# A change to a kernel

A Trainium2 kernel in Tile for eight cores. Each change is traced through the code before it is run; then its result is given, and at the end why.

## The inputs

From the reference program:

~~~python
kernel_name = 'mk_seq_preln_d1_jaxref_r8_404764'
~~~

The reference program's inputs, by name, type and shape, before any split over the cores:

~~~text
L0_attn_hidden_states: bfloat16 [2, 2048, 128]
L0_attn_rel_pos: bfloat16 [1]
L0_attn_Wq: bfloat16 [128, 128]
L0_attn_Wk: bfloat16 [128, 128]
L0_attn_Wv: bfloat16 [128, 128]
L0_attn_Wo: bfloat16 [128, 128]
L0_ffn_Wg: bfloat16 [128, 8]
L0_ffn_W1: bfloat16 [8, 128, 256]
L0_ffn_W2: bfloat16 [8, 256, 128]
~~~

## The kernel

This version passes the check below.

~~~python
import numpy as np
import ml_dtypes
import concourse.bass as bass
from concourse import mybir
from concourse.masks import make_identity
N_HEADS = 8
SEG = 512
NT = 4
EPS = 1e-5
A = mybir.AluOpType
F = mybir.ActivationFunctionType
AX = mybir.AxisListType
BF = mybir.dt.bfloat16
FP = mybir.dt.float32
def input_shard_spec():
    return {"L0_attn_hidden_states": ("core_a", ("core_b", "hbm"), None)}
def _tables():
    gamma = 1.0 - np.exp2(-5.0 - np.arange(N_HEADS, dtype=np.float64))
    i = np.arange(32)
    diff = i[None, :] - i[:, None]
    amask = np.zeros((128, 4, 2, 32))
    for g in range(4):
        for par in range(2):
            blk = np.where(diff >= 0, 0.25 * gamma[2 * g + par] ** diff, 0.0)
            amask[:, g, par, :] = np.tile(blk, (4, 1))
    gh = np.repeat(gamma, 16)
    t = np.arange(SEG)
    kdec = gh[None, None, :] ** (-(128 * np.arange(NT)[None, :, None] + np.arange(128)[:, None, None] + 1.0))
    qdec = 0.25 * gh[:, None] ** (t[None, :] + 1.0)
    par_row = (np.arange(128) // 16) % 2
    smask = (par_row[:, None] == (np.arange(32) // 16)[None, :]).astype(np.float64)
    kt_ = np.concatenate([kdec.reshape(128, -1), smask], axis=1)
    qt_ = np.concatenate([qdec, amask.reshape(128, -1)], axis=1)
    coef = np.zeros((8, 128, 8, 128))
    for p in range(8):
        for r in range(8):
            if r // 4 == p // 4 and r < p:
                coef[p, np.arange(128), r, np.arange(128)] = gh ** (SEG * (p - r))
    return [a.astype(ml_dtypes.bfloat16) for a in (kt_, qt_, coef.reshape(8, 128, 1024))]
def kernel(tc, ins, outs):
    nc = tc.nc
    x = ins["L0_attn_hidden_states"]
    out = outs[0]
    kt_np, qt_np, ct_np = _tables()
    ktab = nc.inline_tensor(kt_np)
    qtab = nc.inline_tensor(qt_np)
    ctab = nc.inline_tensor(ct_np)
    groups = [list(range(8))]
    V, S, G, T = nc.vector, nc.scalar, nc.gpsimd, nc.tensor
    E = mybir.EngineType
    with tc.sbuf_pool(name="sb", bufs=1) as sb, tc.psum_pool(name="ps", bufs=2) as ps, tc.manual_schedule(
            engines={E.PE, E.DVE, E.Activation, E.Pool, E.SP}):
        def bank(tag, dt=FP):
            return ps.tile([128, 512], dt, name="bank" + tag, tag=tag, bufs=4 if tag == "A" else 2)
        xb = sb.tile([128, NT, 128], BF, name="xb")
        nc.sync.dma_start(out=xb[:], in_=x[0].rearrange("(n p) d -> p n d", p=128))
        wr = sb.tile([128, 3, 128], BF, name="wr")
        nc.scalar.dma_start(out=wr[:, 1, :], in_=ins["L0_attn_Wk"][:, :])
        nc.sync.dma_start(out=wr[:, 2, :], in_=ins["L0_attn_Wv"][:, :])
        kta = sb.tile([128, 544], BF, name="kta")
        nc.sync.dma_start(out=kta[:], in_=ktab[:, :])
        kdec = kta[:, 0:512].rearrange("p (n d) -> p n d", n=NT)
        smask = kta[:, 512:544]
        nc.sync.dma_start(out=wr[:, 0, :], in_=ins["L0_attn_Wq"][:, :])
        qta = sb.tile([128, 768], BF, name="qta")
        nc.sync.dma_start(out=qta[:], in_=qtab[:, :])
        qdec = qta[:, 0:512]
        amask = qta[:, 512:768].rearrange("p (g c) -> p g c", g=4)
        wo = sb.tile([128, 128], BF, name="wo")
        nc.sync.dma_start(out=wo[:], in_=ins["L0_attn_Wo"][:, :])
        pid = nc.sync.partition_id()
        diag = sb.tile([128, 8, 128], BF, name="diag")
        nc.sync.dma_start(out=diag[:].rearrange("p r m -> p (r m)"),
                          in_=ctab[bass.ds(pid, 1), :, :].rearrange("o p r -> p (o r)"))
        wg = sb.tile([128, 8], BF, name="wg")
        nc.sync.dma_start(out=wg[:], in_=ins["L0_ffn_Wg"][:, :])
        w1 = sb.tile([128, 8, 128, 2], BF, name="w1")
        w2 = sb.tile([128, 8, 2, 128], BF, name="w2")
        nc.sync.dma_start(out=w1[:].rearrange("p e q k -> p e (q k)"), in_=ins["L0_ffn_W1"].rearrange("e d h -> d e h"))
        nc.sync.dma_start(out=w2[:].rearrange("p e k d -> p e (k d)"),
                          in_=ins["L0_ffn_W2"].rearrange("e (p k) d -> p e (k d)", k=2))
        S.preload_act_table_set("natural_log_exp_and_others")
        idb = sb.tile([128, 128], BF, name="idb")
        make_identity(nc, idb[:])
        ones = sb.tile([128, 1], BF, name="ones")
        G.memset(ones[:], 1.0 / 128)
        epsc = sb.tile([128, 1], FP, name="epsc")
        G.memset(epsc[:], EPS)
        wsb = sb.tile([128, 5, 128], BF, name="wsb")
        G.memset(wsb[:, 0:2, :], 0.0)
        v2 = sb.tile([128, NT, 2, 128], BF, name="v2")
        V.memset(v2[:], 0.0)
        cmat = sb.tile([128, 128], BF, name="cmat")
        V.tensor_scalar(cmat[:], idb[:], -1.0 / 128, None, op0=A.add)
        st = sb.tile([128, NT, 6], FP, name="st")
        mv = sb.tile([128, NT, 2], FP, name="mv")
        ve = sb.tile([128, NT], FP, name="ve")
        rs2 = sb.tile([128, NT], FP, name="rs2")
        lnv = sb.tile([128, NT], FP, name="lnv")
        rs1 = sb.tile([128, NT], FP, name="rs1")
        std = sb.tile([128, NT], FP, name="std")
        nms = sb.tile([128, NT], FP, name="nms")
        xt = sb.tile([128, 512], BF, name="xt")
        for h in range(2):
            b = bank("A", BF)
            for k in range(2):
                T.transpose(b[:, k * 128:(k + 1) * 128], xb[:, 2 * h + k, :], idb[:])
            S.copy(xt[:, 256 * h:256 * h + 256], b[:, 0:256])
        wp = bank("B")
        T.matmul(wp[:, 0:256], cmat[:], wr[:, 1:3, :].rearrange("p a b -> p (a b)"), start=True, stop=True)
        S.copy(wsb[:, 2:4, :].rearrange("p a b -> p (a b)"), wp[:, 0:256])
        def stats(h):
            hs = slice(2 * h, 2 * h + 2)
            for n in (2 * h, 2 * h + 1):
                V.bn_stats(st[:, n, :], xb[:, n, :])
            for n in (2 * h, 2 * h + 1):
                V.bn_aggr(mv[:, n, :], st[:, n, :])
            V.tensor_scalar(ve[:, hs], mv[:, hs, 1], EPS, None, op0=A.add)
            V.reciprocal(rs2[:, hs], ve[:, hs])
        stats(0)
        stats(1)
        kd = sb.tile([128, NT, 128], BF, name="kd")
        for h in range(2):
            kb = bank("A")
            vb = bank("C")
            for k in range(2):
                n = 2 * h + k
                T.matmul(kb[:, k * 128:k * 128 + 128], xt[:, n * 128:n * 128 + 128], wsb[:, 2, :], start=True, stop=True)
                T.matmul(vb[:, k * 128:k * 128 + 128], xt[:, n * 128:n * 128 + 128], wsb[:, 3, :], start=True, stop=True)
            V.tensor_tensor(kd[:, 2 * h:2 * h + 2, :], kb[:, 0:256].rearrange("p (n d) -> p n d", n=2),
                            kdec[:, 2 * h:2 * h + 2, :], op=A.mult)
            for k in range(2):
                n = 2 * h + k
                o = v2[:, n, :, :].rearrange("p a b -> p (a b)")
                for par in range(2):
                    S.activation(v2[:, n, par, :].rearrange("p (g r e) -> p g r e", g=4, r=2)[:, :, par, :],
                                 vb[:, k * 128:k * 128 + 128].rearrange("p (g r e) -> p g r e", g=4, r=2)[:, :, par, :],
                                 F.Copy, scale=rs2[:, n:n + 1])
        wqp = bank("B")
        T.matmul(wqp[:, 0:128], cmat[:], wr[:, 0, :], start=True, stop=True)
        S.copy(wsb[:, 4, :], wqp[:, 0:128])
        for par in range(2):
            G.tensor_copy(wsb[:, par, :].rearrange("p (g r e) -> p g r e", g=4, r=2)[:, :, par, :],
                          wsb[:, 4, :].rearrange("p (g r e) -> p g r e", g=4, r=2)[:, :, par, :])
        kt = sb.tile([128, 512], BF, name="kt")
        ktb = bank("B")
        T.matmul(ktb[:], wsb[:, 2, :], xt[:], start=True, stop=True)
        V.tensor_copy(kt[:], ktb[:])
        def vfull(n, g, rows):
            return v2[rows, n, :, :].rearrange("p a b -> p (a b)").rearrange("p (k e) -> p k e", e=16)[:, 2 * g:2 * g + 10:9, :]
        full = slice(0, 128)
        cgs = [slice(32 * g, 32 * g + 32) for g in range(4)]
        s4 = bank("A")
        for n in range(NT):
            for g in range(4):
                T.matmul(s4[cgs[g], 0:32], kd[:, n, cgs[g]], vfull(n, g, full), start=(n == 0), stop=(n == NT - 1),
                         tile_position=(0, 32 * g))
        lst = sb.tile([128, 32], BF, name="lst")
        V.tensor_tensor(lst[:], s4[:, 0:32], smask, op=A.mult)
        allst = sb.tile([128, 8, 32], BF, name="allst")
        with tc.collective(replica_groups=groups, shared_outs=[allst[:]], sems=1) as cc:
            (recv,) = cc.sems
            inc = cc.remote_dma_broadcast_einops(allst[:], lst[:], remote_sem=recv, repeat="R p f -> S p R f")
            cc.wait_inc(recv, inc, acquire=[allst[:]])
        q2 = sb.tile([128, 2, 512], BF, name="q2")
        for par in range(2):
            b = bank("B" if par == 0 else "C")
            T.matmul(b[:], wsb[:, par, :], xt[:], start=True, stop=True)
            S.copy(q2[:, par, :], b[:])
        q = sb.tile([128, 512], BF, name="q")
        G.tensor_tensor(q[:], q2[:, 0, :], q2[:, 1, :], op=A.add)
        S.activation(lnv[:], ve[:], F.Ln)
        S.activation(rs1[:], lnv[:], F.Exp, scale=-0.5)
        S.activation(std[:], lnv[:], F.Exp, scale=0.5)
        sx = bank("C")
        sy = bank("B")
        for m in range(3):
            for n in range(m + 1):
                for g in range(4):
                    T.matmul(sx[cgs[g], 32 * m:32 * m + 32], kd[:, n, cgs[g]], vfull(n, g, full), start=(n == 0),
                             stop=(n == m), tile_position=(0, 32 * g))
        for n in range(NT):
            for g in range(4):
                r = slice(0, 64)
                T.matmul(sx[cgs[g], 96 + 32 * n:128 + 32 * n], kd[r, n, cgs[g]], vfull(n, g, r), start=True, stop=True,
                         tile_position=(0, 32 * g))
        for n in range(NT):
            for r0, dst, o in ((0, sx, 224), (64, sy, 0)):
                for g in range(4):
                    r = slice(r0, r0 + 32)
                    T.matmul(dst[cgs[g], o + 32 * n:o + 32 * n + 32], kd[r, n, cgs[g]], vfull(n, g, r), start=True,
                             stop=True, tile_position=(r0, 32 * g))
        ssb = sb.tile([128, 15, 32], BF, name="ssb")
        V.tensor_tensor(ssb[:, 0:11, :], sx[:, 0:352].rearrange("p (m c) -> p m c", c=32),
                        smask.unsqueeze(1).to_broadcast([128, 11, 32]), op=A.mult)
        V.tensor_tensor(ssb[:, 11:15, :], sy[:, 0:128].rearrange("p (m c) -> p m c", c=32),
                        smask.unsqueeze(1).to_broadcast([128, 4, 32]), op=A.mult)
        ab = [bank("A") for _ in range(4)]
        for g in range(4):
            for n in range(NT):
                for c in range(4):
                    t0 = n * 128 + c * 32
                    T.matmul(ab[g][32 * c:32 * c + 32, n * 64:n * 64 + 64],
                             kt[32 * g:32 * g + 32, t0:t0 + 32], q2[32 * g:32 * g + 32, :, t0:t0 + 32],
                             start=True, stop=True, tile_position=(32 * g, 32 * c))
        att = sb.tile([128, 4, NT, 2, 32], BF, name="att")
        for g in range(4):
            V.tensor_tensor(att[:, g].rearrange("p n a i -> p n (a i)"),
                            ab[g][:, 0:256].rearrange("p (n c) -> p n c", n=NT),
                            amask[:, g, :].unsqueeze(1).to_broadcast([128, NT, 64]), op=A.mult)
        wst = sb.tile([128, 1, 6], FP, name="wst")
        wmv = sb.tile([128, 2], FP, name="wmv")
        V.bn_stats(wst[:, 0, :], wo[:])
        V.bn_aggr(wmv[:], wst[:, 0, :])
        V.scalar_tensor_tensor(nms[:], mv[:, :, 0], -1.0, std[:], op0=A.mult, op1=A.mult)
        woc = sb.tile([128, 128], BF, name="woc")
        G.tensor_scalar(woc[:], wo[:], wmv[:, 0:1], None, op0=A.subtract)
        xs = sb.tile([128, NT, 128], FP, name="xs")
        xh = sb.tile([128, NT, 128], BF, name="xh")
        xl = sb.tile([128, NT, 128], BF, name="xl")
        for n in range(NT):
            S.activation(xs[:, n, :], xb[:, n, :], F.Identity, scale=std[:, n:n + 1], bias=nms[:, n:n + 1])
        for h in range(2):
            hs = slice(2 * h, 2 * h + 2)
            G.tensor_copy(xh[:, hs, :], xs[:, hs, :])
            G.tensor_tensor(xl[:, hs, :], xs[:, hs, :], xh[:, hs, :], op=A.subtract)
        ob = [bank(t) for t in "BBCC"]
        for g in range(4):
            for n in range(NT):
                for par in range(2):
                    for c in range(4):
                        r = cgs[c]
                        T.matmul(ob[c][cgs[g], 32 * n:32 * n + 32],
                                 v2[r, n, par, 32 * g:32 * g + 32], att[r, g, n, par, :],
                                 start=(par == 0), stop=(par == 1), tile_position=(32 * c, 32 * g))
        oa = sb.tile([128, NT, 4, 32], BF, name="oa")
        for c in range(4):
            S.copy(oa[:, :, c, :], ob[c][:, 0:128].rearrange("p (n i) -> p n i", n=NT))
        ib = bank("A")
        def inter(lo, hi, w, first=False, last=False):
            for g in range(4):
                T.matmul(ib[cgs[g], lo:hi], w[cgs[g], :], q[cgs[g], lo:hi], start=first, stop=last,
                         tile_position=(32 * g, 32 * g))
        for n in range(NT):
            b0 = n * 128
            if n:
                inter(b0, b0 + 128, ssb[:, n - 1, :])
            inter(b0 + 64, b0 + 128, ssb[:, 3 + n, :], first=(n == 0))
            inter(b0 + 32, b0 + 64, ssb[:, 7 + n, :])
            inter(b0 + 96, b0 + 128, ssb[:, 11 + n, :])
        sip = bank("A")
        for r in range(8):
            T.matmul(sip[:, 0:32], diag[:, r, :], allst[:, r, :], start=(r == 0), stop=(r == 7))
        sin = sb.tile([128, 32], BF, name="sin")
        V.tensor_copy(sin[:], sip[:, 0:32])
        inter(0, 32, sin[:])
        inter(32, 512, sin[:], last=True)
        oi = sb.tile([128, 512], BF, name="oi")
        for h in range(2):
            hs = slice(256 * h, 256 * h + 256)
            V.tensor_tensor(oi[:, hs], ib[:, hs], qdec[:, hs], op=A.mult)
        x2b = sb.tile([128, 2, 256], BF, name="x2b")
        x2l = sb.tile([128, 2, 256], BF, name="x2l")
        x2q = sb.tile([128, 2, 256], BF, name="x2q")
        x2p = []
        for h in range(2):
            hs = slice(256 * h, 256 * h + 256)
            b = bank("A")
            x2p.append(b)
            for k in range(2):
                for j, part in enumerate((xh, xl)):
                    T.matmul(b[:, k * 128:k * 128 + 128], part[:, 2 * h + k, :], idb[:], start=(k == 0 and j == 0), stop=False)
            T.matmul(b[:, 0:256], woc[:], oa[:, 2 * h:2 * h + 2, :, :].rearrange("p n c i -> p (n c i)"), start=False, stop=False)
            T.matmul(b[:, 0:256], woc[:], oi[:, hs], start=False, stop=True)
            S.copy(x2b[:, h, :], b[:, 0:256])
            V.scalar_tensor_tensor(x2l[:, h, :], b[:, 0:256], 1.0, x2b[:, h, :], op0=A.mult, op1=A.subtract)
            G.tensor_tensor(x2q[:, h, :], x2b[:, h, :], x2b[:, h, :], op=A.mult)
        ops = [bank("C"), bank("C")]
        cw = sb.tile([128, 2, 8, 2], FP, name="cw")
        def gate():
            gb = bank("B")
            for n in range(NT):
                h, k = n // 2, n % 2
                c = slice(k * 128, k * 128 + 128)
                T.matmul(gb[:, n * 8:n * 8 + 8], x2b[:, h, c], wg[:], start=True, stop=False)
                T.matmul(gb[:, n * 8:n * 8 + 8], x2l[:, h, c], wg[:], start=False, stop=True)
            for n in range(NT):
                h, k = n // 2, n % 2
                c = slice(k * 128, k * 128 + 128)
                T.matmul(gb[:, 32 + n:33 + n], x2q[:, h, c], ones[:], start=True, stop=True)
            t4 = [128, NT]
            t48 = [128, NT, 8]
            def tl(shape, name):
                return sb.tile(shape, FP, name=name)
            def bc(a):
                return a.unsqueeze(2).to_broadcast(t48)
            vv, l2, g2, r22, sr = [tl(t4, "g" + str(i)) for i in range(5)]
            V.tensor_tensor(vv[:], gb[:, 32:36], rs2[:], op=A.mult)
            S.activation(l2[:], vv[:], F.Ln, bias=epsc[:])
            S.activation(g2[:], l2[:], F.Exp, scale=-0.5)
            S.activation(r22[:], l2[:], F.Exp, scale=-1.0)
            V.tensor_tensor(sr[:], g2[:], rs1[:], op=A.mult)
            z, mx, zs, ex, sel, pm = [tl(t48, "h" + str(i)) for i in range(6)]
            V.tensor_tensor(z[:], gb[:, 0:32].rearrange("p (n e) -> p n e", e=8), bc(sr[:]), op=A.mult)
            for n in range(NT):
                V.max(mx[:, n, :], z[:, n, :])
            V.tensor_tensor(zs[:], z[:], mx[:, :, 0:1].to_broadcast(t48), op=A.subtract)
            S.activation(ex[:], zs[:], F.Exp)
            V.tensor_tensor(sel[:], z[:], mx[:, :, 1:2].to_broadcast(t48), op=A.is_ge)
            rr0 = tl(t4, "rr0")
            V.tensor_tensor(rr0[:], r22[:], rs1[:], op=A.mult)
            V.tensor_tensor(pm[:], ex[:], sel[:], op=A.mult)
            ssum, tsum, den, rd, rr = [tl(t4, "i" + str(i)) for i in range(5)]
            V.tensor_reduce(ssum[:], ex[:], axis=AX.X, op=A.add)
            V.tensor_reduce(tsum[:], pm[:], axis=AX.X, op=A.add)
            V.scalar_tensor_tensor(den[:], ssum[:], 1e-8, tsum[:], op0=A.mult, op1=A.add)
            V.reciprocal(rd[:], den[:])
            V.tensor_tensor(rr[:], rd[:], rr0[:], op=A.mult)
            V.tensor_tensor(cw[:].rearrange("p h e k -> p h k e"),
                            pm[:].rearrange("p (h k) e -> p h k e", h=2),
                            rr[:].rearrange("p (h k) -> p h k", h=2).unsqueeze(3).to_broadcast([128, 2, 2, 8]), op=A.mult)
        steps = [(h, e) for h in range(2) for e in range(8)]
        rsq = {}
        ybs = {}
        ycs = {}
        def s_w1(s):
            h, e = steps[s]
            hb = bank("A")
            for k in range(2):
                T.matmul(hb[:, k * 256:k * 256 + 256], w1[:, e, :, k], x2b[:, h, :], start=True, stop=True)
            r = sb.tile([128, 512], BF, name="r", tag="r", bufs=4)
            S.activation(r[:], hb[:], F.Relu)
            rsq[s] = r
        def s_sq(s):
            r2 = sb.tile([128, 512], BF, name="r2", tag="r2", bufs=4)
            eng = G if s % 16 in POOL_SQ else V
            eng.tensor_tensor(r2[:], rsq[s][:], rsq[s][:], op=A.mult)
            rsq[s] = r2
        def s_w2(s):
            h, e = steps[s]
            if e % 2 == 0:
                ybs[s // 2] = bank("B")
            yb = ybs[s // 2]
            for k in range(2):
                c0 = ((e % 2) * 2 + k) * 128
                for hh in range(2):
                    T.matmul(yb[:, c0:c0 + 128], rsq[s][:, hh * 256 + k * 128:hh * 256 + k * 128 + 128], w2[:, e, hh, :],
                             start=(hh == 0), stop=(hh == 1))
            if e % 2 == 1:
                yc = sb.tile([128, 4, 128], BF, name="yc", tag="yc", bufs=2)
                V.tensor_tensor(yc[:], yb[:].rearrange("p (a d) -> p a d", a=4),
                                cw[:, h, e - 1:e + 1, :].rearrange("p e k -> p (e k)").unsqueeze(2).to_broadcast([128, 4, 128]), op=A.mult)
                ycs[s // 2] = yc
        def s_sum(p):
            h, ep = p // 4, p % 4
            for de in range(2):
                T.matmul(ops[h][:, 0:256], idb[:], ycs[p][:, 2 * de:2 * de + 2, :].rearrange("p a d -> p (a d)"),
                         start=False, stop=(ep == 3 and de == 1))
        def s_attn(h):
            for k in range(2):
                n = 2 * h + k
                T.matmul(ops[h][:, k * 128:k * 128 + 128], oa[:, n].rearrange("p c i -> p (c i)"), wo[:], start=(k == 0), stop=False)
                T.matmul(ops[h][:, k * 128:k * 128 + 128], oi[:, n * 128:n * 128 + 128], wo[:], start=False, stop=False)
        def s_fin(h):
            fin = sb.tile([128, 2, 128], BF, name=f"fin{h}")
            for k in range(2):
                n = 2 * h + k
                V.scalar_tensor_tensor(fin[:, k, :], ops[h][:, k * 128:k * 128 + 128], rs1[:, n:n + 1], xb[:, n, :],
                                       op0=A.mult, op1=A.add)
            ev = sb.tile([128, 8, 256], BF, name=f"ev{h}")
            with tc.collective(replica_groups=groups, shared_outs=[ev[:]], sems=1) as cc:
                (recv,) = cc.sems
                inc = cc.remote_dma_broadcast_einops(ev[:], fin[:].rearrange("p a d -> p (a d)"), remote_sem=recv,
                                                     repeat="R p f -> S p R f")
                cc.wait_inc(recv, inc, acquire=[ev[:]])
            od = out.rearrange("b (s h n p) d -> h b s p n d", s=4, h=2, n=2, p=128)
            for b in range(2):
                for s in range(4):
                    nc.sync.dma_start(out=od[h, b, s], in_=ev[:, b * 4 + s, :].rearrange("p (n d) -> p n d", n=2))
        POOL_SQ = (0, 1, 4, 7, 10, 12)
        L1, L2, L3 = 1, 3, 5
        for t in range(16 + L3 + 1):
            if t < 16:
                s_w1(t)
            if t == 1:
                gate()
                s_attn(0)
                s_attn(1)
            if 0 <= t - L1 < 16:
                s_sq(t - L1)
            if 0 <= t - L2 < 16:
                s_w2(t - L2)
            if 0 <= t - L3 < 16 and (t - L3) % 2 == 1:
                s_sum((t - L3) // 2)
                if (t - L3) % 8 == 7:
                    s_fin((t - L3) // 8)
~~~

## The check

Each version is built for the chip and then run in the instruction-level simulator with its race detector on. The run must end, and the outputs must be finite and agree with the reference within bounds. A version can fail by a data race, a semaphore race, a deadlock, NaN or inf, wrong values, a read of memory that it has not written, or a refusal by the build. The simulator fills memory that was never written with NaN and refuses most reads of bytes that still belong to an earlier tile. Tile gives a tile its slot at its first write; tiles of one tag take their slots in the order in which the code first writes them, while other ready work may be reordered; a deadlock over slots is found when the kernel is built.

## Change 1, to the kernel above

~~~diff
--- before.py
+++ after.py
@@ -16,21 +16,22 @@
     return {"L0_attn_hidden_states": ("core_a", ("core_b", "hbm"), None)}
 def _tables():
     gamma = 1.0 - np.exp2(-5.0 - np.arange(N_HEADS, dtype=np.float64))
-    i = np.arange(32)
+    i = np.arange(64)
     diff = i[None, :] - i[:, None]
-    amask = np.zeros((128, 4, 2, 32))
+    amask = np.zeros((2, 64, 4, 64))
     for g in range(4):
         for par in range(2):
-            blk = np.where(diff >= 0, 0.25 * gamma[2 * g + par] ** diff, 0.0)
-            amask[:, g, par, :] = np.tile(blk, (4, 1))
+            amask[par, :, g, :] = np.where(diff >= 0, 0.25 * gamma[2 * g + par] ** np.maximum(diff, 0), 0.0)
     gh = np.repeat(gamma, 16)
     t = np.arange(SEG)
     kdec = gh[None, None, :] ** (-(128 * np.arange(NT)[None, :, None] + np.arange(128)[:, None, None] + 1.0))
     qdec = 0.25 * gh[:, None] ** (t[None, :] + 1.0)
     par_row = (np.arange(128) // 16) % 2
     smask = (par_row[:, None] == (np.arange(32) // 16)[None, :]).astype(np.float64)
+    head = np.arange(128) // 16
+    bmask = (head[:, None] == head[None, :]).astype(np.float64)
     kt_ = np.concatenate([kdec.reshape(128, -1), smask], axis=1)
-    qt_ = np.concatenate([qdec, amask.reshape(128, -1)], axis=1)
+    qt_ = np.concatenate([qdec, amask.reshape(128, -1), bmask], axis=1)
     coef = np.zeros((8, 128, 8, 128))
     for p in range(8):
         for r in range(8):
@@ -39,33 +40,38 @@
     return [a.astype(ml_dtypes.bfloat16) for a in (kt_, qt_, coef.reshape(8, 128, 1024))]
 def kernel(tc, ins, outs):
     nc = tc.nc
+    E = mybir.EngineType
+    with tc.sbuf_pool(name="sb", bufs=1) as sb, tc.psum_pool(name="ps", bufs=2) as ps, tc.manual_schedule(
+            engines={E.PE, E.DVE, E.Activation, E.Pool, E.SP}):
+        allst = sb.tile([128, 8, 32], BF, name="allst")
+        ev = [sb.tile([128, 8, 256], BF, name=f"ev{h}") for h in range(2)]
+        with tc.collective(replica_groups=[list(range(8))], shared_outs=[allst[:], ev[0][:], ev[1][:]], sems=3) as cc:
+            _body(tc, nc, ins, outs[0], sb, ps, cc, allst, ev)
+def _body(tc, nc, ins, out, sb, ps, cc, allst, ev):
     x = ins["L0_attn_hidden_states"]
-    out = outs[0]
     kt_np, qt_np, ct_np = _tables()
     ktab = nc.inline_tensor(kt_np)
     qtab = nc.inline_tensor(qt_np)
     ctab = nc.inline_tensor(ct_np)
-    groups = [list(range(8))]
     V, S, G, T = nc.vector, nc.scalar, nc.gpsimd, nc.tensor
-    E = mybir.EngineType
-    with tc.sbuf_pool(name="sb", bufs=1) as sb, tc.psum_pool(name="ps", bufs=2) as ps, tc.manual_schedule(
-            engines={E.PE, E.DVE, E.Activation, E.Pool, E.SP}):
+    if True:
         def bank(tag, dt=FP):
             return ps.tile([128, 512], dt, name="bank" + tag, tag=tag, bufs=4 if tag == "A" else 2)
         xb = sb.tile([128, NT, 128], BF, name="xb")
         nc.sync.dma_start(out=xb[:], in_=x[0].rearrange("(n p) d -> p n d", p=128))
         wr = sb.tile([128, 3, 128], BF, name="wr")
-        nc.scalar.dma_start(out=wr[:, 1, :], in_=ins["L0_attn_Wk"][:, :])
-        nc.sync.dma_start(out=wr[:, 2, :], in_=ins["L0_attn_Wv"][:, :])
+        nc.sync.dma_start(out=wr[:, 0, :], in_=ins["L0_attn_Wk"][:, :])
+        nc.sync.dma_start(out=wr[:, 1, :], in_=ins["L0_attn_Wv"][:, :])
         kta = sb.tile([128, 544], BF, name="kta")
         nc.sync.dma_start(out=kta[:], in_=ktab[:, :])
-        kdec = kta[:, 0:512].rearrange("p (n d) -> p n d", n=NT)
+        kdec = kta[:, 0:512]
         smask = kta[:, 512:544]
-        nc.sync.dma_start(out=wr[:, 0, :], in_=ins["L0_attn_Wq"][:, :])
-        qta = sb.tile([128, 768], BF, name="qta")
+        nc.sync.dma_start(out=wr[:, 2, :], in_=ins["L0_attn_Wq"][:, :])
+        qta = sb.tile([128, 896], BF, name="qta")
         nc.sync.dma_start(out=qta[:], in_=qtab[:, :])
         qdec = qta[:, 0:512]
         amask = qta[:, 512:768].rearrange("p (g c) -> p g c", g=4)
+        bmask = qta[:, 768:896]
         wo = sb.tile([128, 128], BF, name="wo")
         nc.sync.dma_start(out=wo[:], in_=ins["L0_attn_Wo"][:, :])
         pid = nc.sync.partition_id()
@@ -76,9 +82,15 @@
         nc.sync.dma_start(out=wg[:], in_=ins["L0_ffn_Wg"][:, :])
         w1 = sb.tile([128, 8, 128, 2], BF, name="w1")
         w2 = sb.tile([128, 8, 2, 128], BF, name="w2")
-        nc.sync.dma_start(out=w1[:].rearrange("p e q k -> p e (q k)"), in_=ins["L0_ffn_W1"].rearrange("e d h -> d e h"))
-        nc.sync.dma_start(out=w2[:].rearrange("p e k d -> p e (k d)"),
-                          in_=ins["L0_ffn_W2"].rearrange("e (p k) d -> p e (k d)", k=2))
+        w1f = w1[:].rearrange("p e q k -> p e (q k)")
+        w2f = w2[:].rearrange("p e k d -> p e (k d)")
+        w1d = ins["L0_ffn_W1"].rearrange("e d h -> d e h")
+        w2d = ins["L0_ffn_W2"].rearrange("e (p k) d -> p e (k d)", k=2)
+        def load(dst, src, q):
+            nc.sync.dma_start(out=dst[:, 2 * q:2 * q + 2, :], in_=src[:, 2 * q:2 * q + 2, :])
+        for q in range(4):
+            load(w1f, w1d, q)
+            load(w2f, w2d, q)
         S.preload_act_table_set("natural_log_exp_and_others")
         idb = sb.tile([128, 128], BF, name="idb")
         make_identity(nc, idb[:])
@@ -86,192 +98,141 @@
         G.memset(ones[:], 1.0 / 128)
         epsc = sb.tile([128, 1], FP, name="epsc")
         G.memset(epsc[:], EPS)
-        wsb = sb.tile([128, 5, 128], BF, name="wsb")
-        G.memset(wsb[:, 0:2, :], 0.0)
-        v2 = sb.tile([128, NT, 2, 128], BF, name="v2")
-        V.memset(v2[:], 0.0)
+        vd = sb.tile([128, 8, 128], BF, name="vd")
+        V.memset(vd[:], 0.0)
         cmat = sb.tile([128, 128], BF, name="cmat")
         V.tensor_scalar(cmat[:], idb[:], -1.0 / 128, None, op0=A.add)
         st = sb.tile([128, NT, 6], FP, name="st")
         mv = sb.tile([128, NT, 2], FP, name="mv")
-        ve = sb.tile([128, NT], FP, name="ve")
-        rs2 = sb.tile([128, NT], FP, name="rs2")
         lnv = sb.tile([128, NT], FP, name="lnv")
         rs1 = sb.tile([128, NT], FP, name="rs1")
-        std = sb.tile([128, NT], FP, name="std")
-        nms = sb.tile([128, NT], FP, name="nms")
+        xn = sb.tile([128, NT, 128], BF, name="xn")
+        xr = sb.tile([128, 512], BF, name="xr")
         xt = sb.tile([128, 512], BF, name="xt")
+        xrp = bank("B", BF)
+        for n in range(NT):
+            T.transpose(xrp[:, n * 128:(n + 1) * 128], xb[:, n, :], idb[:])
         for h in range(2):
-            b = bank("A", BF)
-            for k in range(2):
-                T.transpose(b[:, k * 128:(k + 1) * 128], xb[:, 2 * h + k, :], idb[:])
-            S.copy(xt[:, 256 * h:256 * h + 256], b[:, 0:256])
-        wp = bank("B")
-        T.matmul(wp[:, 0:256], cmat[:], wr[:, 1:3, :].rearrange("p a b -> p (a b)"), start=True, stop=True)
-        S.copy(wsb[:, 2:4, :].rearrange("p a b -> p (a b)"), wp[:, 0:256])
-        def stats(h):
             hs = slice(2 * h, 2 * h + 2)
             for n in (2 * h, 2 * h + 1):
                 V.bn_stats(st[:, n, :], xb[:, n, :])
             for n in (2 * h, 2 * h + 1):
                 V.bn_aggr(mv[:, n, :], st[:, n, :])
-            V.tensor_scalar(ve[:, hs], mv[:, hs, 1], EPS, None, op0=A.add)
-            V.reciprocal(rs2[:, hs], ve[:, hs])
-        stats(0)
-        stats(1)
-        kd = sb.tile([128, NT, 128], BF, name="kd")
+            S.activation(lnv[:, hs], mv[:, hs, 1], F.Ln, bias=epsc[:])
+            S.activation(rs1[:, hs], lnv[:, hs], F.Exp, scale=-0.5)
         for h in range(2):
-            kb = bank("A")
-            vb = bank("C")
+            b = bank("A", BF)
             for k in range(2):
                 n = 2 * h + k
-                T.matmul(kb[:, k * 128:k * 128 + 128], xt[:, n * 128:n * 128 + 128], wsb[:, 2, :], start=True, stop=True)
-                T.matmul(vb[:, k * 128:k * 128 + 128], xt[:, n * 128:n * 128 + 128], wsb[:, 3, :], start=True, stop=True)
-            V.tensor_tensor(kd[:, 2 * h:2 * h + 2, :], kb[:, 0:256].rearrange("p (n d) -> p n d", n=2),
-                            kdec[:, 2 * h:2 * h + 2, :], op=A.mult)
-            for k in range(2):
-                n = 2 * h + k
-                o = v2[:, n, :, :].rearrange("p a b -> p (a b)")
-                for par in range(2):
-                    S.activation(v2[:, n, par, :].rearrange("p (g r e) -> p g r e", g=4, r=2)[:, :, par, :],
-                                 vb[:, k * 128:k * 128 + 128].rearrange("p (g r e) -> p g r e", g=4, r=2)[:, :, par, :],
-                                 F.Copy, scale=rs2[:, n:n + 1])
-        wqp = bank("B")
-        T.matmul(wqp[:, 0:128], cmat[:], wr[:, 0, :], start=True, stop=True)
-        S.copy(wsb[:, 4, :], wqp[:, 0:128])
-        for par in range(2):
-            G.tensor_copy(wsb[:, par, :].rearrange("p (g r e) -> p g r e", g=4, r=2)[:, :, par, :],
-                          wsb[:, 4, :].rearrange("p (g r e) -> p g r e", g=4, r=2)[:, :, par, :])
-        kt = sb.tile([128, 512], BF, name="kt")
-        ktb = bank("B")
-        T.matmul(ktb[:], wsb[:, 2, :], xt[:], start=True, stop=True)
-        V.tensor_copy(kt[:], ktb[:])
-        def vfull(n, g, rows):
-            return v2[rows, n, :, :].rearrange("p a b -> p (a b)").rearrange("p (k e) -> p k e", e=16)[:, 2 * g:2 * g + 10:9, :]
-        full = slice(0, 128)
+                V.tensor_scalar(xn[:, n, :], xb[:, n, :], mv[:, n, 0:1], rs1[:, n:n + 1], op0=A.subtract, op1=A.mult)
+                T.transpose(b[:, k * 128:(k + 1) * 128], xn[:, n, :], idb[:])
+            S.copy(xt[:, 256 * h:256 * h + 256], b[:, 0:256])
+        pmask = sb.tile([128, 2], FP, name="pmask")
+        G.tensor_copy(pmask[:], smask[:, 0:32:16])
+        kd = sb.tile([128, NT, 128], BF, name="kd")
+        vn = sb.tile([128, NT, 128], BF, name="vn")
+        kb = bank("C")
+        vb = bank("C")
+        for n in range(NT):
+            ns = slice(n * 128, n * 128 + 128)
+            T.matmul(kb[:, ns], xt[:, ns], wr[:, 0, :], start=True, stop=True)
+            T.matmul(vb[:, ns], xt[:, ns], wr[:, 1, :], start=True, stop=True)
+        V.tensor_tensor(kd[:].rearrange("p n d -> p (n d)"), kb[:], kdec, op=A.mult)
+        S.copy(vn[:].rearrange("p n d -> p (n d)"), vb[:])
+        ktb = bank("A")
+        T.matmul(ktb[:], wr[:, 0, :], xt[:], start=True, stop=True)
+        kt2 = sb.tile([128, 8, 2, 64], BF, name="kt2")
+        S.activation(kt2[:, :, 0, :], ktb[:].rearrange("p (c j) -> p c j", c=8), F.Copy, scale=pmask[:, 0:1])
+        V.tensor_scalar(kt2[:, :, 1, :], ktb[:].rearrange("p (c j) -> p c j", c=8), pmask[:, 1:2], None, op0=A.mult)
         cgs = [slice(32 * g, 32 * g + 32) for g in range(4)]
+        qtb = bank("A")
         s4 = bank("A")
         for n in range(NT):
             for g in range(4):
-                T.matmul(s4[cgs[g], 0:32], kd[:, n, cgs[g]], vfull(n, g, full), start=(n == 0), stop=(n == NT - 1),
+                T.matmul(s4[cgs[g], 0:32], kd[:, n, cgs[g]], vn[:, n, cgs[g]], start=(n == 0), stop=(n == NT - 1),
                          tile_position=(0, 32 * g))
         lst = sb.tile([128, 32], BF, name="lst")
         V.tensor_tensor(lst[:], s4[:, 0:32], smask, op=A.mult)
-        allst = sb.tile([128, 8, 32], BF, name="allst")
-        with tc.collective(replica_groups=groups, shared_outs=[allst[:]], sems=1) as cc:
-            (recv,) = cc.sems
-            inc = cc.remote_dma_broadcast_einops(allst[:], lst[:], remote_sem=recv, repeat="R p f -> S p R f")
-            cc.wait_inc(recv, inc, acquire=[allst[:]])
-        q2 = sb.tile([128, 2, 512], BF, name="q2")
-        for par in range(2):
-            b = bank("B" if par == 0 else "C")
-            T.matmul(b[:], wsb[:, par, :], xt[:], start=True, stop=True)
-            S.copy(q2[:, par, :], b[:])
+        inc0 = cc.remote_dma_broadcast_einops(allst[:], lst[:], remote_sem=cc.sems[0], repeat="R p f -> S p R f")
+        cc.wait_inc(cc.sems[0], inc0, acquire=[allst[:]])
+        T.matmul(qtb[:], wr[:, 2, :], xt[:], start=True, stop=True)
         q = sb.tile([128, 512], BF, name="q")
-        G.tensor_tensor(q[:], q2[:, 0, :], q2[:, 1, :], op=A.add)
-        S.activation(lnv[:], ve[:], F.Ln)
-        S.activation(rs1[:], lnv[:], F.Exp, scale=-0.5)
-        S.activation(std[:], lnv[:], F.Exp, scale=0.5)
-        sx = bank("C")
-        sy = bank("B")
-        for m in range(3):
-            for n in range(m + 1):
-                for g in range(4):
-                    T.matmul(sx[cgs[g], 32 * m:32 * m + 32], kd[:, n, cgs[g]], vfull(n, g, full), start=(n == 0),
-                             stop=(n == m), tile_position=(0, 32 * g))
-        for n in range(NT):
-            for g in range(4):
-                r = slice(0, 64)
-                T.matmul(sx[cgs[g], 96 + 32 * n:128 + 32 * n], kd[r, n, cgs[g]], vfull(n, g, r), start=True, stop=True,
+        S.copy(q[:], qtb[:])
+        qd = sb.tile([128, 512], BF, name="qd")
+        G.tensor_tensor(qd[:], q[:], qdec, op=A.mult)
+        for m in range(2):
+            b = bank("B")
+            for c in range(4):
+                t0 = (4 * m + c) * 64
+                T.matmul(b[:, c * 128:c * 128 + 128],
+                         xt[:, t0:t0 + 64].unsqueeze(1).to_broadcast([128, 2, 64]), wr[:, 1, :], start=True, stop=True)
+            for par in range(2):
+                rows = slice(64 * par, 64 * par + 64)
+                S.copy(vd[rows, 4 * m:4 * m + 4, :].rearrange("p c (g r e) -> p (c g) r e", g=4, r=2)[:, :, par, :],
+                       b[rows, :].rearrange("p (c r e) -> p c r e", c=16, r=2)[:, :, par, :])
+        ab = [bank("A") for _ in range(4)]
+        att = sb.tile([128, 4, 8, 64], BF, name="att")
+        for g in range(4):
+            for c in range(8):
+                T.matmul(ab[g][:, c * 64:c * 64 + 64], kt2[cgs[g], c, :, :].rearrange("p a j -> p (a j)"),
+                         q[cgs[g], c * 64:c * 64 + 64], start=True, stop=True, tile_position=(32 * g, 0))
+        tb = bank("C")
+        hb_ = bank("C")
+        for n in range(3):
+            T.matmul(tb[:, n * 128:n * 128 + 128], kd[:, n, :], vn[:, n, :], start=True, stop=True)
+        for n in range(NT):
+            T.matmul(hb_[:, n * 128:n * 128 + 128], kd[0:64, n, :], vn[0:64, n, :], start=True, stop=True)
+        def mask_att(g):
+            m = amask[:, g, :].unsqueeze(1).to_broadcast([128, 8, 64])
+            if g == 3:
+                raw = sb.tile([128, 8, 64], BF, name="raw")
+                S.copy(raw[:].rearrange("p c i -> p (c i)"), ab[g][:])
+                G.tensor_tensor(att[:, g], raw[:], m, op=A.mult)
+            else:
+                V.tensor_tensor(att[:, g], ab[g][:].rearrange("p (c i) -> p c i", c=8), m, op=A.mult)
+        mask_att(0)
+        mask_att(1)
+        mask_att(3)
+        mask_att(2)
+        ssb = sb.tile([128, 7, 128], BF, name="ssb")
+        V.tensor_tensor(ssb[:, 0:3, :], tb[:, 0:384].rearrange("p (m c) -> p m c", m=3),
+                        bmask.unsqueeze(1).to_broadcast([128, 3, 128]), op=A.mult)
+        V.tensor_tensor(ssb[:, 3:7, :], hb_[:].rearrange("p (m c) -> p m c", m=4),
+                        bmask.unsqueeze(1).to_broadcast([128, 4, 128]), op=A.mult)
+        S.copy(xr[:], xrp[:, 0:512])
+        ob = bank("B")
+        for g in range(4):
+            for c in range(8):
+                T.matmul(ob[cgs[g], c * 64:c * 64 + 64], vd[:, c, cgs[g]], att[:, g, c, :], start=(c == 0), stop=False,
                          tile_position=(0, 32 * g))
-        for n in range(NT):
-            for r0, dst, o in ((0, sx, 224), (64, sy, 0)):
-                for g in range(4):
-                    r = slice(r0, r0 + 32)
-                    T.matmul(dst[cgs[g], o + 32 * n:o + 32 * n + 32], kd[r, n, cgs[g]], vfull(n, g, r), start=True,
-                             stop=True, tile_position=(r0, 32 * g))
-        ssb = sb.tile([128, 15, 32], BF, name="ssb")
-        V.tensor_tensor(ssb[:, 0:11, :], sx[:, 0:352].rearrange("p (m c) -> p m c", c=32),
-                        smask.unsqueeze(1).to_broadcast([128, 11, 32]), op=A.mult)
-        V.tensor_tensor(ssb[:, 11:15, :], sy[:, 0:128].rearrange("p (m c) -> p m c", c=32),
-                        smask.unsqueeze(1).to_broadcast([128, 4, 32]), op=A.mult)
-        ab = [bank("A") for _ in range(4)]
-        for g in range(4):
-            for n in range(NT):
-                for c in range(4):
-                    t0 = n * 128 + c * 32
-                    T.matmul(ab[g][32 * c:32 * c + 32, n * 64:n * 64 + 64],
-                             kt[32 * g:32 * g + 32, t0:t0 + 32], q2[32 * g:32 * g + 32, :, t0:t0 + 32],
-                             start=True, stop=True, tile_position=(32 * g, 32 * c))
-        att = sb.tile([128, 4, NT, 2, 32], BF, name="att")
-        for g in range(4):
-            V.tensor_tensor(att[:, g].rearrange("p n a i -> p n (a i)"),
-                            ab[g][:, 0:256].rearrange("p (n c) -> p n c", n=NT),
-                            amask[:, g, :].unsqueeze(1).to_broadcast([128, NT, 64]), op=A.mult)
-        wst = sb.tile([128, 1, 6], FP, name="wst")
-        wmv = sb.tile([128, 2], FP, name="wmv")
-        V.bn_stats(wst[:, 0, :], wo[:])
-        V.bn_aggr(wmv[:], wst[:, 0, :])
-        V.scalar_tensor_tensor(nms[:], mv[:, :, 0], -1.0, std[:], op0=A.mult, op1=A.mult)
-        woc = sb.tile([128, 128], BF, name="woc")
-        G.tensor_scalar(woc[:], wo[:], wmv[:, 0:1], None, op0=A.subtract)
-        xs = sb.tile([128, NT, 128], FP, name="xs")
-        xh = sb.tile([128, NT, 128], BF, name="xh")
-        xl = sb.tile([128, NT, 128], BF, name="xl")
-        for n in range(NT):
-            S.activation(xs[:, n, :], xb[:, n, :], F.Identity, scale=std[:, n:n + 1], bias=nms[:, n:n + 1])
-        for h in range(2):
-            hs = slice(2 * h, 2 * h + 2)
-            G.tensor_copy(xh[:, hs, :], xs[:, hs, :])
-            G.tensor_tensor(xl[:, hs, :], xs[:, hs, :], xh[:, hs, :], op=A.subtract)
-        ob = [bank(t) for t in "BBCC"]
-        for g in range(4):
-            for n in range(NT):
-                for par in range(2):
-                    for c in range(4):
-                        r = cgs[c]
-                        T.matmul(ob[c][cgs[g], 32 * n:32 * n + 32],
-                                 v2[r, n, par, 32 * g:32 * g + 32], att[r, g, n, par, :],
-                                 start=(par == 0), stop=(par == 1), tile_position=(32 * c, 32 * g))
-        oa = sb.tile([128, NT, 4, 32], BF, name="oa")
-        for c in range(4):
-            S.copy(oa[:, :, c, :], ob[c][:, 0:128].rearrange("p (n i) -> p n i", n=NT))
-        ib = bank("A")
-        def inter(lo, hi, w, first=False, last=False):
-            for g in range(4):
-                T.matmul(ib[cgs[g], lo:hi], w[cgs[g], :], q[cgs[g], lo:hi], start=first, stop=last,
-                         tile_position=(32 * g, 32 * g))
-        for n in range(NT):
-            b0 = n * 128
-            if n:
-                inter(b0, b0 + 128, ssb[:, n - 1, :])
-            inter(b0 + 64, b0 + 128, ssb[:, 3 + n, :], first=(n == 0))
-            inter(b0 + 32, b0 + 64, ssb[:, 7 + n, :])
-            inter(b0 + 96, b0 + 128, ssb[:, 11 + n, :])
-        sip = bank("A")
+        for n in range(3):
+            T.matmul(ob[:, 128 * n + 128:512], ssb[:, n, :], qd[:, 128 * n + 128:512], start=False, stop=False)
+        for n in range(NT):
+            hs = slice(n * 128 + 64, n * 128 + 128)
+            T.matmul(ob[:, hs], ssb[:, 3 + n, :], qd[:, hs], start=False, stop=False)
+        sip = bank("B")
         for r in range(8):
             T.matmul(sip[:, 0:32], diag[:, r, :], allst[:, r, :], start=(r == 0), stop=(r == 7))
-        sin = sb.tile([128, 32], BF, name="sin")
-        V.tensor_copy(sin[:], sip[:, 0:32])
-        inter(0, 32, sin[:])
-        inter(32, 512, sin[:], last=True)
-        oi = sb.tile([128, 512], BF, name="oi")
-        for h in range(2):
-            hs = slice(256 * h, 256 * h + 256)
-            V.tensor_tensor(oi[:, hs], ib[:, hs], qdec[:, hs], op=A.mult)
+        sin = sb.tile([128, 4, 32], BF, name="sin")
+        V.tensor_tensor(sin[:], sip[:, 0:32].unsqueeze(1).to_broadcast([128, 4, 32]),
+                        bmask.rearrange("p (g c) -> p g c", g=4), op=A.mult)
+        T.matmul(ob[:], sin[:].rearrange("p g c -> p (g c)"), qd[:], start=False, stop=True)
+        o = sb.tile([128, 512], BF, name="o")
+        S.copy(o[:, 0:256], ob[:, 0:256])
+        V.tensor_copy(o[:, 256:512], ob[:, 256:512])
+        wsum = sb.tile([128, 1], FP, name="wsum")
+        V.tensor_reduce(wsum[:], wo[:], axis=AX.X, op=A.add)
+        wob = sb.tile([128, 1], BF, name="wob")
+        V.tensor_scalar(wob[:], wsum[:], -1.0 / 128, None, op0=A.mult)
         x2b = sb.tile([128, 2, 256], BF, name="x2b")
         x2l = sb.tile([128, 2, 256], BF, name="x2l")
         x2q = sb.tile([128, 2, 256], BF, name="x2q")
-        x2p = []
         for h in range(2):
             hs = slice(256 * h, 256 * h + 256)
             b = bank("A")
-            x2p.append(b)
-            for k in range(2):
-                for j, part in enumerate((xh, xl)):
-                    T.matmul(b[:, k * 128:k * 128 + 128], part[:, 2 * h + k, :], idb[:], start=(k == 0 and j == 0), stop=False)
-            T.matmul(b[:, 0:256], woc[:], oa[:, 2 * h:2 * h + 2, :, :].rearrange("p n c i -> p (n c i)"), start=False, stop=False)
-            T.matmul(b[:, 0:256], woc[:], oi[:, hs], start=False, stop=True)
+            T.matmul(b[:, 0:256], cmat[:], xr[:, hs], start=True, stop=False)
+            T.matmul(b[:, 0:256], wo[:], o[:, hs], start=False, stop=False)
+            T.matmul(b[:, 0:256], wob[:, 0:1].to_broadcast([128, 128]), o[:, hs], start=False, stop=True)
             S.copy(x2b[:, h, :], b[:, 0:256])
             V.scalar_tensor_tensor(x2l[:, h, :], b[:, 0:256], 1.0, x2b[:, h, :], op0=A.mult, op1=A.subtract)
             G.tensor_tensor(x2q[:, h, :], x2b[:, h, :], x2b[:, h, :], op=A.mult)
@@ -292,30 +253,25 @@
             t48 = [128, NT, 8]
             def tl(shape, name):
                 return sb.tile(shape, FP, name=name)
-            def bc(a):
-                return a.unsqueeze(2).to_broadcast(t48)
-            vv, l2, g2, r22, sr = [tl(t4, "g" + str(i)) for i in range(5)]
-            V.tensor_tensor(vv[:], gb[:, 32:36], rs2[:], op=A.mult)
-            S.activation(l2[:], vv[:], F.Ln, bias=epsc[:])
+            l2, g2, r22 = [tl(t4, "g" + str(i)) for i in range(3)]
+            S.activation(l2[:], gb[:, 32:36], F.Ln, bias=epsc[:])
             S.activation(g2[:], l2[:], F.Exp, scale=-0.5)
             S.activation(r22[:], l2[:], F.Exp, scale=-1.0)
-            V.tensor_tensor(sr[:], g2[:], rs1[:], op=A.mult)
             z, mx, zs, ex, sel, pm = [tl(t48, "h" + str(i)) for i in range(6)]
-            V.tensor_tensor(z[:], gb[:, 0:32].rearrange("p (n e) -> p n e", e=8), bc(sr[:]), op=A.mult)
+            V.tensor_tensor(z[:], gb[:, 0:32].rearrange("p (n e) -> p n e", e=8),
+                            g2[:].unsqueeze(2).to_broadcast(t48), op=A.mult)
             for n in range(NT):
                 V.max(mx[:, n, :], z[:, n, :])
             V.tensor_tensor(zs[:], z[:], mx[:, :, 0:1].to_broadcast(t48), op=A.subtract)
             S.activation(ex[:], zs[:], F.Exp)
             V.tensor_tensor(sel[:], z[:], mx[:, :, 1:2].to_broadcast(t48), op=A.is_ge)
-            rr0 = tl(t4, "rr0")
-            V.tensor_tensor(rr0[:], r22[:], rs1[:], op=A.mult)
             V.tensor_tensor(pm[:], ex[:], sel[:], op=A.mult)
             ssum, tsum, den, rd, rr = [tl(t4, "i" + str(i)) for i in range(5)]
             V.tensor_reduce(ssum[:], ex[:], axis=AX.X, op=A.add)
             V.tensor_reduce(tsum[:], pm[:], axis=AX.X, op=A.add)
             V.scalar_tensor_tensor(den[:], ssum[:], 1e-8, tsum[:], op0=A.mult, op1=A.add)
             V.reciprocal(rd[:], den[:])
-            V.tensor_tensor(rr[:], rd[:], rr0[:], op=A.mult)
+            V.tensor_tensor(rr[:], rd[:], r22[:], op=A.mult)
             V.tensor_tensor(cw[:].rearrange("p h e k -> p h k e"),
                             pm[:].rearrange("p (h k) e -> p h k e", h=2),
                             rr[:].rearrange("p (h k) -> p h k", h=2).unsqueeze(3).to_broadcast([128, 2, 2, 8]), op=A.mult)
@@ -359,24 +315,17 @@
         def s_attn(h):
             for k in range(2):
                 n = 2 * h + k
-                T.matmul(ops[h][:, k * 128:k * 128 + 128], oa[:, n].rearrange("p c i -> p (c i)"), wo[:], start=(k == 0), stop=False)
-                T.matmul(ops[h][:, k * 128:k * 128 + 128], oi[:, n * 128:n * 128 + 128], wo[:], start=False, stop=False)
+                T.matmul(ops[h][:, k * 128:k * 128 + 128], o[:, n * 128:n * 128 + 128], wo[:], start=(k == 0), stop=False)
         def s_fin(h):
             fin = sb.tile([128, 2, 128], BF, name=f"fin{h}")
-            for k in range(2):
-                n = 2 * h + k
-                V.scalar_tensor_tensor(fin[:, k, :], ops[h][:, k * 128:k * 128 + 128], rs1[:, n:n + 1], xb[:, n, :],
-                                       op0=A.mult, op1=A.add)
-            ev = sb.tile([128, 8, 256], BF, name=f"ev{h}")
-            with tc.collective(replica_groups=groups, shared_outs=[ev[:]], sems=1) as cc:
-                (recv,) = cc.sems
-                inc = cc.remote_dma_broadcast_einops(ev[:], fin[:].rearrange("p a d -> p (a d)"), remote_sem=recv,
-                                                     repeat="R p f -> S p R f")
-                cc.wait_inc(recv, inc, acquire=[ev[:]])
+            V.tensor_tensor(fin[:], ops[h][:, 0:256].rearrange("p (k d) -> p k d", k=2), xb[:, 2 * h:2 * h + 2, :], op=A.add)
+            inc = cc.remote_dma_broadcast_einops(ev[h][:], fin[:].rearrange("p a d -> p (a d)"), remote_sem=cc.sems[1 + h],
+                                                 repeat="R p f -> S p R f")
+            cc.wait_inc(cc.sems[1 + h], inc, acquire=[ev[h][:]])
             od = out.rearrange("b (s h n p) d -> h b s p n d", s=4, h=2, n=2, p=128)
             for b in range(2):
                 for s in range(4):
-                    nc.sync.dma_start(out=od[h, b, s], in_=ev[:, b * 4 + s, :].rearrange("p (n d) -> p n d", n=2))
+                    nc.sync.dma_start(out=od[h, b, s], in_=ev[h][:, b * 4 + s, :].rearrange("p (n d) -> p n d", n=2))
         POOL_SQ = (0, 1, 4, 7, 10, 12)
         L1, L2, L3 = 1, 3, 5
         for t in range(16 + L3 + 1):
~~~

### Trace

1. The diff, in order.
 - Tables: `amask` becomes (2,64,4,64), `bmask` [128,128] is added, and `qt_` grows to 512+256+128 = 896 columns.
 - One `tc.collective` now wraps `_body`, with `allst`, `ev[0]`, `ev[1]` and `sems=3`.
 - `wr` is reordered to Wk, Wv, Wq, all on sync. `w1` and `w2` load in four parts each.
 - Normalisation moves to the front: `xn`, `xt`, and raw `xrp`/`xr` (tag B).
 - Attention is rebuilt: `kt2`, `vd`, `qd`, `ab`, `tb`, `hb_`, `ob`, `sip`. Tags A, B and C change their order of use.
 - x2 uses `cmat`, `wo` and `wob`. The gate and `s_fin` lose their `rs1`/`rs2` factors.

2. Tables. `diff` has rows j and columns i, so `amask[par, j, g, i]` is 0.25·gamma^(i−j) for i≥j. Reshape to (128,256) puts row par·64+j first and g·64+i second, matching `"p (g c)"` with g=4. `smask[:, 0:32:16]` takes columns 0 and 16, which are the indicators for parity 0 and parity 1. `pmask` is correct, and Pool reads SBUF only there.

3. Weights and names. `wr[:,0]` feeds K and `ktb`, `wr[:,1]` feeds V, `wr[:,2]` feeds `qtb`; the DMAs match. Load q covers experts 2q and 2q+1, so q=0..3 covers 0..7. No removed name (`ve`, `rs2`, `std`, `oa`, `oi`, `groups`) appears in the remaining code. `epsc` is set by Pool before Ln reads it.

4. Tag B, two slots. First writes in order: `xrp`, `b` (m=0), `b` (m=1), `ob`, `sip`, `gb`, the `ybs`. Question: `xrp` is released only by `S.copy(xr[:], xrp[:, 0:512])`, which stands on ScalarE after the m=1 copies; can m=1 deadlock? `xrp` holds slot 0 and m=0 holds slot 1. The ScalarE copies into `vd[..., 0:4]` finish with m=0 before m=1 is first written, so slot 1 is free and m=1 can take it. This rests on slots coming from a free pool, as Tile describes, and not on strict rotation. `ob` then follows the release of `xrp` or m=1, both read before it; `sip` takes the other. `sip` is read by `sin`, so `gb` can follow. No cycle appears.

5. Tag A, four slots. Two transpose banks, `ktb`, then `s4`, then `qtb`. `qtb` is declared before `s4` but first written after it; the slot goes by first write. The fifth tile needs the first transpose bank, read by the first xt copy much earlier. The four `ab` need `ktb`, `s4` and `qtb` drained by `kt2`, `lst` and `q`, none of which depends on `ab`. The x2 banks follow the masks. Tag C goes `kb`/`vb`, `tb`/`hb_`, `ops` pair, each pair read before the next is needed.

6. Intra-chunk attention. `kt2[p, c, par, j]` flattens to 128 stationary columns par·64+j. For g=0, c=0: K=32 rows, 128 output rows, 64 columns, into `ab[0]`; g=3, c=7 fills columns 448..511 of `ab[3]`. Different row tiles write different banks, which answers the row-tile hazard in the Trainium skill's PSUM page.
 `xt[:, t0:t0+64]` broadcast twice gives V rows in the same (par, j) order. For m=1, c=3, t0=448. The copies take rows 64·par and only parity columns; the merge `(c g)` is regular, c step 128 over four g steps of 32. `V.memset(vd[:], 0.0)` fills the other parity.

7. Accumulation in `ob`. `start=(c == 0)` with `tile_position=(0, 32 * g)` writes one quadrant. By the PSUM page it clears the bits of that bank in that quadrant only; c=1..7 then overwrite clear columns. After g=3 all four quadrants have 512 columns set, so the `ssb`, half-block and `sin` matmuls add. No later start hits that bank. `b` for x2 starts once over columns 0:256. `ops` starts at k=0 and overwrites at k=1 on clear bits.

8. Inter-block values. `tb[n]` holds block n alone; it is applied to `qd[:, 128n+128:512]`, so block 3 gets n=0,1,2. `hb_` takes tokens 0..63 of each n and serves columns n·128+64 to n·128+127. Decays multiply to gamma^(t'−t). `sip` carries rank decay and 32 pair columns; repeating by g and masking with `bmask` places the pair in its own columns. The smallest gamma, 31/32, gives about 1e7 at 512, finite in bf16.

9. Removed scaling. `xn` is fully normalised, so q, k and v need no later `rs1`. `cmat` has diagonal 127/128 and off-diagonal −1/128, exact in bf16. `wob` is minus the row mean of Wo, broadcast over outputs, so it subtracts the mean. Variance is then in true units: `gb[:, 32:36]` plus eps. Squared relu needs g2² = `r22`, which `rr` has. `fin = ops + xb` follows.

10. Engine pairs on one bank. `S.copy(o[:, 0:256]...)` and `V.tensor_copy(o[:, 256:512]...)` read the same `ob` bank; the PSUM page counts read against read as a collision. Tile serialises two engines on one bank of one tensor, so they are ordered. The two `kt2` reads of `ktb` get the same ordering.

11. Operands. Two [P,1] scalars `mv` and `rs1` are both fp32. No VectorE instruction takes two PSUM tensors. Pool reads `raw`, not `ab[3]`. Stationary operands with step 0 (`xt` and `wob` broadcasts) are new; the skill's fast-load step range −1023..1024 includes 0. Accumulations write fp32.

12. Collective. Each broadcast has its own semaphore 0, 1, 2 and its own destination, and each wait names its `acquire`. `sip` reads `allst` and the output DMAs read `ev[h]` after those waits. No semaphore has two increment sources within a core's program beyond its one broadcast. How a collective treats unrelated instructions inside it is not printed.

13. Forecast: no fault follows from the lines. The riskiest new access is m=1 of tag B while `xrp` stays live; it closes by the m=0 copies into `vd`, which free the other slot. Residual risk lies in the wide collective and step-0 weights. A pass is expected.

Verdict before the run: it passes the check (chance of passing: 77 in 100).

### Result

The version was refused by the build.

~~~text
AssertionError: matmul: the stationary operand (lhsT) lowers to [[512, 128], [0, 2], [1, 64]], which must be a [K, M] pattern with exactly one free dimension (got 3 dims including the partition dim); slice or rearrange lhsT so its free dims merge (the compiler back end: "RHS AP can only have one free dimension")
~~~

## Why change 1 failed

Another version passed the same check. Against the failing version:

~~~diff
--- before.py
+++ after.py
@@ -160,16 +160,16 @@
         S.copy(q[:], qtb[:])
         qd = sb.tile([128, 512], BF, name="qd")
         G.tensor_tensor(qd[:], q[:], qdec, op=A.mult)
-        for m in range(2):
-            b = bank("B")
-            for c in range(4):
-                t0 = (4 * m + c) * 64
-                T.matmul(b[:, c * 128:c * 128 + 128],
-                         xt[:, t0:t0 + 64].unsqueeze(1).to_broadcast([128, 2, 64]), wr[:, 1, :], start=True, stop=True)
+        vdb = bank("B")
+        for c in range(8):
             for par in range(2):
-                rows = slice(64 * par, 64 * par + 64)
-                S.copy(vd[rows, 4 * m:4 * m + 4, :].rearrange("p c (g r e) -> p (c g) r e", g=4, r=2)[:, :, par, :],
-                       b[rows, :].rearrange("p (c r e) -> p c r e", c=16, r=2)[:, :, par, :])
+                T.matmul(vdb[64 * par:64 * par + 64, c * 64:c * 64 + 64], xt[:, c * 64:c * 64 + 64],
+                         wr[:, 1, :].rearrange("p (g r e) -> p g r e", g=4, r=2)[:, :, par, :], start=True, stop=True,
+                         tile_position=(0, 64 * par))
+        for par in range(2):
+            rows = slice(64 * par, 64 * par + 64)
+            S.copy(vd[rows].rearrange("p c (g r e) -> p (c g) r e", g=4, r=2)[:, :, par, :],
+                   vdb[rows, :].rearrange("p (c e) -> p c e", e=16))
         ab = [bank("A") for _ in range(4)]
         att = sb.tile([128, 4, 8, 64], BF, name="att")
         for g in range(4):
~~~

The refusal comes from the stationary operand of the new V matmul, `xt[:, t0:t0 + 64].unsqueeze(1).to_broadcast([128, 2, 64])`. `xt` has 512 elements per row, so the operand lowers to `[512, 128]` for the partitions, `[0, 2]` for the repeat and `[1, 64]` for the tokens. The two free dims cannot merge: a single run of 128 columns would need the outer step to be 64, the inner count times the inner step, and it is 0.

The rule comes from the message: lhsT must be a [K, M] pattern with exactly one free dimension. The first trip, m=0 and c=0, already breaks it, and the assertion stops the build there.

The repair loads `xt[:, c * 64:c * 64 + 64]`, one free dim of 64 columns. It makes the two parity copies with two matmuls, into rows 0 to 63 and 64 to 127 of `vdb`, with the matching `tile_position=(0, 64 * par)`. The parity selection moves to the moving operand, a rearranged slice of `wr[:, 1, :]`. This cures the fault rather than silencing the check: no stationary operand with two free dims that cannot merge remains, and `vd` receives the same blocks.

On a chip. The build refuses this version, so no program exists and nothing reaches a chip.

The trace in hindsight. Step 11 went wrong. It wrote that "Stationary operands with step 0 (`xt` and `wob` broadcasts) are new; the skill's fast-load step range −1023..1024 includes 0". That range limits one column step for fast weight load; it says nothing about two steps. The step tested the value 0 and never counted dims, and it put two unlike operands together. `wob[:, 0:1].to_broadcast([128, 128])` is one free dim, `[0, 128]`, and it also stands in the passing version. The `xt` operand has two.

Writing the shape `[128, 2, 64]` as step and count pairs would have shown an outer step of 0 against the 64 needed to merge. Step 6 did this flattening for `kt2`, where par steps 64 over 64 tokens and merges into 128 columns, but for `xt` it checked only the (par, j) order of the rows and the last `t0`. The tag B account of step 4 describes two `vd` banks; the passing version has one, so that pressure is gone.

To carry over. When a change passes a broadcast or rearranged view as a matmul's stationary operand, write its free dims as step and count pairs and check that they merge into one; a repeat over a run of several columns does not.
